# A change to a kernel

A Trainium2 kernel in Tile. Each change is traced through the code before it is run; then its result is given, and at the end why.

## The inputs

From the reference program:

~~~python
kernel_name = 'mk_seq_postln_d2_jaxref_r8_99eb1a'
~~~

The reference program's inputs, by name, type and shape:

~~~text
L0_attn_x: float32 [2, 1024, 128]
L0_attn_Wq: float32 [512, 128]
L0_attn_Wk: float32 [512, 128]
L0_attn_Wv: float32 [1024, 128]
L0_attn_Wg: float32 [1024, 128]
L0_attn_Wo: float32 [128, 1024]
L0_attn_gn_weight: float32 [1024]
L0_attn_gn_bias: float32 [1024]
L0_ffn_norm1_w: float32 [128]
L0_ffn_norm2_w: float32 [128]
L0_ffn_Wq: float32 [128, 128]
L0_ffn_Wdkv: float32 [64, 128]
L0_ffn_Wuk: float32 [128, 64]
L0_ffn_Wuv: float32 [128, 64]
L0_ffn_Wo: float32 [128, 128]
L0_ffn_ln_g: float32 [64]
L0_ffn_ln_b: float32 [64]
L0_ffn_gate_w: float32 [4, 128]
L0_ffn_gate_b: float32 [4]
L0_ffn_W1: float32 [4, 512, 128]
L0_ffn_b1: float32 [4, 512]
L0_ffn_W2: float32 [4, 128, 512]
L0_ffn_b2: float32 [4, 128]
L1_attn_Wq: float32 [128, 128]
L1_attn_bq: float32 [128]
L1_attn_Wk: float32 [128, 128]
L1_attn_bk: float32 [128]
L1_attn_Wv: float32 [128, 128]
L1_attn_bv: float32 [128]
L1_attn_Wo: float32 [128, 128]
L1_ffn_weight: float32 [128, 128]
~~~

## The kernel

This version passes the check below.

~~~python
from contextlib import ExitStack
import concourse.bass as bass
import concourse.tile as tile
from concourse import mybir
from concourse.masks import make_causal_mask, make_identity
from concourse._compat import with_exitstack
F32 = mybir.dt.float32
AF = mybir.ActivationFunctionType
ALU = mybir.AluOpType
AX = mybir.AxisListType
PSUM = bass.MemoryType.PSUM
P = 128
B, T = 2, 1024
BT = 512
NB = T // BT
NC = BT // P
RH, RD, RV = 8, 64, 128
NG, GH, HD = 4, 4, 8
HW = 32
ONE, NEG0, NEG1 = 8, 9, 10
NE, FF = 4, 512
NF = FF // P
NEG = -1.0e9
NH = NG * GH
VW = HD + 1
VN = (NH - 1) * VW + HW
AHEAD = 11
def _columns(*parts):
    at, out = 0, {}
    for name, n in parts:
        out[name] = (at, n)
        at += n
    return out, at
R_CONST, R_CONST_N = _columns(
    ("cs", 2 * T), ("decay", RH * P), ("gq", RH // 2 * P), ("gk", RH), ("gc", RH // 2)
)
R_W, R_W_N = _columns(
    ("wq", 512), ("wqs", 512), ("wk", 512), ("wks", 512), ("wg", 1024), ("wv", 1024), ("wo", 1024)
)
COLS, COLS_N = _columns(
    ("gn_w", RH), ("gn_b", RH), ("norm1", 1), ("norm2", 1), ("ln_g", 1), ("ln_b", 1),
    ("b1", NE * NF), ("bq", NG), ("bk", NG),
    ("one", 1), ("q_first", 1), ("q_last", 1), ("k_first", 1), ("k_last", 1),
)
M_W, M_W_N = _columns(
    ("wq", 512), ("wqs", 512), ("wdkv", 64), ("wo", 128), ("gate", NE), ("w1", NE * FF), ("w2", NE * FF)
)
M_K, M_K_N = _columns(("wuk", 512), ("wuks", 512), ("wuv", 128))
L_W, L_W_N = _columns(("wq", 512), ("wk", 512), ("wv", 128), ("wo", 128), ("wt", 128))
ROWS, ROWS_N = _columns(("b2", NE * P), ("gate_b", NE), ("bv", P))
@with_exitstack
def block_kernel(
    ctx: ExitStack,
    tc: tile.TileContext,
    x: bass.AP,
    r_const: bass.AP,
    r_w: bass.AP,
    cols: bass.AP,
    m_const: bass.AP,
    m_w: bass.AP,
    m_k: bass.AP,
    l_w: bass.AP,
    rows: bass.AP,
    out: bass.AP,
):
    nc = tc.nc
    const = ctx.enter_context(tc.tile_pool(name="const", bufs=1))
    keep = ctx.enter_context(tc.tile_pool(name="keep", bufs=1))
    small = ctx.enter_context(tc.tile_pool(name="small", bufs=4))
    pools = {}
    def open_banks(stack):
        pools["ps"] = stack.enter_context(tc.tile_pool(name="ps", bufs=3, space=PSUM))
        pools["po"] = stack.enter_context(tc.tile_pool(name="po", bufs=2, space=PSUM))
    def wide(name):
        return pools["ps"].tile([P, 2, BT], F32, tag="wide", name=name)
    def bank(name):
        return pools["po"].tile([P, BT], F32, tag="bank", name=name)
    def mm(o, lhsT, rhs, start=True, stop=True):
        nc.tensor.matmul(o, lhsT, rhs, start=start, stop=stop)
    ident = const.tile([P, P], F32, name="ident")
    make_identity(nc, ident)
    causal = const.tile([P, BT], F32, name="causal")
    nc.gpsimd.memset(causal, 0.0)
    make_causal_mask(nc, causal[:, BT - P :], mask_val=-1.0e30)
    nhalf = const.tile([P, 16], F32, name="nhalf")
    nc.gpsimd.memset(nhalf, -0.5)
    ones = const.tile([P, P], F32, name="ones")
    nc.gpsimd.memset(ones, 1.0)
    rank = const.tile([P, NE], F32, name="rank")
    for e in range(NE):
        nc.gpsimd.memset(rank[:, e : e + 1], float(NE - e))
    def dims(j):
        return slice(j * HW, j * HW + HD)
    def dense_rows(j):
        return slice(j * HD * NG, (j + 1) * HD * NG)
    cols_sb = const.tile([P, COLS_N], F32, name="cols_sb")
    nc.scalar.dma_start(out=cols_sb, in_=cols)
    def col(name, i=0, rows_=P):
        at, _ = COLS[name]
        return cols_sb[:rows_, at + i : at + i + 1]
    def rstd(var, n, eps, mult=1.0):
        r = small.tile([P, n], F32, tag=f"rstd{n}", name="rstd")
        nc.gpsimd.tensor_scalar(r, var, mult, eps, ALU.mult, ALU.add)
        nc.gpsimd.tensor_tensor(r, r, nhalf[:, :n], ALU.pow)
        return r
    def moments(parts):
        n = len(parts)
        st = small.tile([P, n, 6], F32, tag=f"st{n}", name="st")
        mv = small.tile([P, n, 2], F32, tag=f"mv{n}", name="mv")
        for i, part in enumerate(parts):
            nc.vector.bn_stats(st[:, i, :], part)
            nc.vector.bn_aggr(mv[:, i, :], st[:, i, :])
        return mv
    def normalize(outs, parts, eps):
        mv = moments(parts)
        r = rstd(mv[:, :, 1], len(parts), eps)
        for i, (o, part) in enumerate(zip(outs, parts)):
            nc.vector.tensor_scalar(
                o, part, mv[:, i, 0:1], r[:, i : i + 1], ALU.subtract, ALU.mult
            )
    x1 = [[keep.tile([P, NC, P], F32, name=f"x1_{b}_{k}") for k in range(NB)] for b in range(B)]
    with ExitStack() as rc:
        rps = rc.enter_context(tc.tile_pool(name="rps", bufs=2, space=PSUM))
        rpo = rc.enter_context(tc.tile_pool(name="rpo", bufs=2, space=PSUM))
        racc = rc.enter_context(tc.tile_pool(name="racc", bufs=1, space=PSUM))
        rconst = rc.enter_context(tc.tile_pool(name="rconst", bufs=1))
        two = rc.enter_context(tc.tile_pool(name="r2", bufs=2))
        x_sb = {}
        def load_x(m):
            t = two.tile([P, NC, P], F32, tag="x", name=f"x_{m}", bufs=3)
            nc.sync.dma_start(
                out=t, in_=x[m * BT : (m + 1) * BT, :].rearrange("(c p) d -> p c d", p=P)
            )
            x_sb[m] = t
        load_x(0)
        rw = {}
        for i, (name, (at, n)) in enumerate(R_W.items()):
            rw[name] = rconst.tile([P, n], F32, name=f"r_{name}")
            (nc.sync, nc.scalar)[i % 2].dma_start(out=rw[name], in_=r_w[:, at : at + n])
            if i == 1:
                cs = rconst.tile([P, 2, T], F32, name="r_cs")
                at, n = R_CONST["cs"]
                cs_in = r_const[:, at : at + n].rearrange("p (a t) -> p a t", a=2)
                nc.gpsimd.dma_start(out=cs[:, :, :P], in_=cs_in[:, :, :P])
                at = n
                rest = rconst.tile([P, R_CONST_N - n], F32, name="r_rest")
                nc.gpsimd.dma_start(out=rest, in_=r_const[:, at:])
                nc.gpsimd.dma_start(out=cs[:, :, P:], in_=cs_in[:, :, P:])
        def load(src, pack, n_rows, engine, prefix):
            got = {}
            for name, (at, n) in pack.items():
                got[name] = const.tile([n_rows, n], F32, name=f"{prefix}_{name}")
                engine.dma_start(out=got[name], in_=src[:, at : at + n])
            return got
        mcs = const.tile([P, 2 * T], F32, name="mcs")
        for j in range(GH):
            nc.sync.dma_start(
                out=mcs[dense_rows(j), :],
                in_=m_const[dims(j), :].unsqueeze(1).to_broadcast([HD, NG, 2 * T]),
            )
        mw = load(m_w, {n: M_W[n] for n in M_W if n not in ("w1", "w2")}, P, nc.sync, "m")
        mk = load(m_k, M_K, 64, nc.sync, "mk")
        lw = load(l_w, L_W, P, nc.sync, "l")
        for got, names in ((mw, ("wq", "wqs")), (mk, ("wuk", "wuks")), (lw, ("wq", "wk"))):
            for name in names:
                full = got[name].rearrange("p (g j w) -> p j w g", j=GH, w=HW)
                dense = const.tile([full.shape[0], P], F32, name=f"dense_{name}_{len(got)}")
                nc.gpsimd.tensor_copy(
                    dense.rearrange("p (j d g) -> p j d g", j=GH, d=HD), full[:, :, :HD, :]
                )
                got[name] = dense
        bias = {}
        for name in ("bq", "bk"):
            at, _ = COLS[name]
            bias[name] = const.tile([P, 1], F32, name=f"dense_{name}")
            for j in range(GH):
                nc.scalar.dma_start(out=bias[name][dense_rows(j), :], in_=cols[dims(j), at : at + NG])
        rowb = const.tile([P, ROWS_N], F32, name="rowb")
        nc.gpsimd.dma_start(out=rowb, in_=rows.partition_broadcast(P))
        def row(name):
            at, n = ROWS[name]
            return rowb[:, at : at + n]
        def const_of(name):
            at, n = R_CONST[name]
            at -= R_CONST["cs"][1]
            return rest[:, at : at + n]
        decay = const_of("decay")
        gq = const_of("gq").rearrange("p (g t) -> p g t", g=RH // 2)
        gk = const_of("gk")
        gc = const_of("gc")
        wo = rw["wo"].rearrange("p (h f) -> p h f", h=RH)
        wv = rconst.tile([P, RH, RV], F32, name="r_wvc")
        def center():
            mean = rconst.tile([P, RH], F32, name="r_mean")
            wv_in = rw["wv"].rearrange("p (h v) -> p h v", h=RH)
            nc.vector.tensor_reduce(mean, wv_in, AX.X, ALU.add)
            nc.vector.tensor_scalar(mean, mean, 1.0 / RV, None, ALU.mult)
            nc.vector.tensor_tensor(
                wv, wv_in, mean.unsqueeze(2).to_broadcast([P, RH, RV]), ALU.subtract
            )
        wv_rows = wv.rearrange("p h v -> p (h v)")
        RG = RH // 2
        n_chunks = B * T // P
        per_seq = T // P
        def rwide(name):
            return rps.tile([P, 2, RG, P], F32, tag="rwide", name=name)
        def rbank(name):
            return rpo.tile([P, BT], F32, tag="rbank", name=name)
        xT, qT, kT, qd, sg, v, res, mv, pout, state, on = ({} for _ in range(11))
        def transpose_x(n):
            m, c = divmod(n, NC)
            if c == 0 and m + 1 < B * NB:
                load_x(m + 1)
            tp = rbank("xT_ps")
            nc.tensor.transpose(tp[:, :P], x_sb[m][:, c, :], ident)
            xT[n] = two.tile([P, P], F32, tag="xT", name="xT", bufs=3)
            nc.scalar.copy(xT[n], tp[:, :P])
        def rotary(n, w, ws, dst, tag):
            pr = rwide("pr")
            for i, name in enumerate((w, ws)):
                for g in range(RG):
                    mm(pr[:, i, g, :], rw[name][:, g * P : (g + 1) * P], xT[n])
            at = n % per_seq * P
            tt = two.tile([P, 2, RG, P], F32, tag="rope", name="rope")
            nc.vector.tensor_tensor(
                tt, pr, cs[:, :, at : at + P].unsqueeze(2).to_broadcast([P, 2, RG, P]), ALU.mult
            )
            dst[n] = two.tile([P, RG, P], F32, tag=tag, name=tag)
            nc.gpsimd.tensor_tensor(dst[n], tt[:, 0], tt[:, 1], ALU.add)
        def decayed_q(n):
            qd[n] = two.tile([P, RG, P], F32, tag="qd", name="qd")
            nc.gpsimd.tensor_tensor(qd[n], qT[n], gq, ALU.mult)
        def gate(n):
            pg = rwide("pg")
            for h in range(RH):
                mm(pg[:, h % 2, h // 2, :], rw["wg"][:, h * P : (h + 1) * P], xT[n])
            sg[n] = two.tile([P, 2, RG, P], F32, tag="sg", name="sg")
            nc.scalar.activation(sg[n], pg, AF.Silu)
        def values(n):
            pv = rwide("pv")
            for i in range(2):
                mm(
                    pv[:, i].rearrange("p g v -> p (g v)"), xT[n],
                    wv_rows[:, i * BT : (i + 1) * BT],
                )
            v[n] = two.tile([P, RH, RV], F32, tag="v", name="v")
            nc.scalar.copy(v[n].rearrange("p h v -> p (h v)"), pv.rearrange("p a g v -> p (a g v)"))
        def opens(n):
            return n % per_seq == 0
        def scores(n):
            psc = rwide("psc")
            for g in range(RG):
                for a in range(2):
                    rws = slice(a * RD, (a + 1) * RD)
                    mm(psc[:, a, g, :], kT[n][rws, g, :], qT[n][rws, g, :])
            sm = two.tile([P, 2, RG, P], F32, tag="sm", name="sm")
            nc.vector.tensor_tensor(
                sm.rearrange("p a g t -> p (a g t)"), psc.rearrange("p a g t -> p (a g t)"),
                decay, ALU.mult,
            )
            pout[n] = racc.tile([P, 2, RG, P], F32, tag="pout", name="pout")
            if not opens(n):
                for g in range(RG):
                    for a in range(2):
                        rws = slice(a * RD, (a + 1) * RD)
                        nc.tensor.matmul(
                            pout[n][:, a, g, :], qd[n][rws, g, :], state[n - 1][rws, g, :],
                            start=g == 0, stop=False, skip_group_check=True,
                        )
            return sm
        def keys_by_token(n):
            pk = rbank("pk")
            for g in range(RG):
                nc.tensor.transpose(pk[:, g * P : (g + 1) * P], kT[n][:, g, :], ident)
            kd = two.tile([P, RH, RD], F32, tag="kd", name="kd")
            nc.vector.tensor_tensor(
                kd,
                pk.rearrange("p (h d) -> p h d", h=RH),
                gk.unsqueeze(2).to_broadcast([P, RH, RD]),
                ALU.mult,
            )
            return kd
        def weighted(n, sm):
            for g in range(RG):
                for a in range(2):
                    nc.tensor.matmul(
                        pout[n][:, a, g, :], sm[:, a, g, :], v[n][:, 2 * g + a, :],
                        start=opens(n) and g == 0, stop=True, skip_group_check=True,
                    )
        def carry(n, kd):
            pst = rbank("pst")
            for h in range(RH):
                g, a = divmod(h, 2)
                mm(pst[a * RD : (a + 1) * RD, g * P : (g + 1) * P], kd[:, h, :], v[n][:, h, :])
            new = two.tile([P, RG, RV], F32, tag="state", name="state")
            flat_new = new.rearrange("p g v -> p (g v)")
            if opens(n):
                nc.vector.tensor_copy(flat_new, pst)
            else:
                old = two.tile([P, RG, RV], F32, tag="old", name="old")
                nc.gpsimd.tensor_tensor(
                    old, state[n - 1], gc.unsqueeze(2).to_broadcast([P, RG, RV]), ALU.mult
                )
                nc.vector.tensor_tensor(flat_new, pst, old.rearrange("p g v -> p (g v)"), ALU.add)
            state[n] = new
        def group_norm(n):
            sq = two.tile([P, 2, RG, P], F32, tag="sq", name="sq")
            nc.scalar.activation(sq, pout[n], AF.Square)
            ss = small.tile([P, RH], F32, tag="ss8", name="ss8")
            nc.vector.tensor_reduce(
                ss, sq.rearrange("p a g v -> p (a g) v"), AX.X, ALU.add
            )
            return rstd(ss, RH, 1e-5, 1.0 / RV)
        def normal(n, r):
            on[n] = two.tile([P, 2, RG, P], F32, tag="on", name="on")
            nc.vector.tensor_tensor(
                on[n], pout[n],
                r.rearrange("p (a g) -> p a g", a=2).unsqueeze(3).to_broadcast([P, 2, RG, P]),
                ALU.mult,
            )
        def gated(n):
            pt = rwide("pt")
            for a in range(2):
                for g in range(RG):
                    nc.tensor.transpose(pt[:, a, g, :], on[n][:, a, g, :], ident)
            og = two.tile([P, 2, RG, P], F32, tag="og", name="og")
            return pt, og
        def affine(n, pt, og, heads):
            for i in heads:
                a, g = divmod(i, RG)
                h = 2 * g + a
                nc.scalar.activation(
                    og[:, a, g, :], pt[:, a, g, :], AF.Identity, bias=col("gn_b", h), scale=col("gn_w", h)
                )
        def output(n, og):
            py = rbank("py")
            for i in range(RH):
                a, g = divmod(i, RG)
                mm(py[:, :P], og[:, a, g, :], wo[:, 2 * g + a, :], start=i == 0, stop=i == RH - 1)
            m, c = divmod(n, NC)
            if c == 0:
                res[m] = two.tile([P, NC, P], F32, tag="res", name="res")
                mv[m] = small.tile([P, NC, 2], F32, tag="mv4", name="mv4")
            nc.vector.tensor_tensor(res[m][:, c, :], py[:, :P], x_sb[m][:, c, :], ALU.add)
            st = small.tile([P, 6], F32, tag="st", name="st")
            nc.vector.bn_stats(st, res[m][:, c, :])
            nc.vector.bn_aggr(mv[m][:, c, :], st)
            return (m, rstd(mv[m][:, :, 1], NC, 1e-5)) if c == NC - 1 else None
        def layer_norm(m, r):
            b, k = divmod(m, NB)
            for c in range(NC):
                nc.vector.tensor_scalar(
                    x1[b][k][:, c, :], res[m][:, c, :], mv[m][:, c, 0:1], r[:, c : c + 1],
                    ALU.subtract, ALU.mult,
                )
        with tc.manual_schedule():
            transpose_x(0)
            rotary(0, "wq", "wqs", qT, "qT")
            rotary(0, "wk", "wks", kT, "kT")
            transpose_x(1)
            decayed_q(0)
            gate(0)
            center()
            values(0)
            block = None
            for n in range(n_chunks + 1):
                now, nxt, before = n < n_chunks, n + 1 < n_chunks, n > 0
                keeps = now and not opens(n + 1)
                if now:
                    sm = scores(n)
                    if keeps:
                        kd = keys_by_token(n)
                if before:
                    pt, og = gated(n - 1)
                    affine(n - 1, pt, og, range(4))
                if now:
                    weighted(n, sm)
                    if keeps:
                        carry(n, kd)
                    r = group_norm(n)
                if nxt:
                    rotary(n + 1, "wq", "wqs", qT, "qT")
                if before:
                    affine(n - 1, pt, og, range(4, RH))
                    nc.vector.tensor_tensor(og, og, sg[n - 1], ALU.mult)
                if n + 2 < n_chunks:
                    transpose_x(n + 2)
                if nxt:
                    rotary(n + 1, "wk", "wks", kT, "kT")
                    decayed_q(n + 1)
                    gate(n + 1)
                if now:
                    normal(n, r)
                if block:
                    layer_norm(*block)
                    block = None
                if before:
                    block = output(n - 1, og)
                if nxt:
                    values(n + 1)
            layer_norm(*block)
    late = ctx.enter_context(tc.tile_pool(name="late", bufs=1))
    for i, name in enumerate(("w1", "w2")):
        at, n = M_W[name]
        mw[name] = late.tile([P, n], F32, name=f"m_{name}")
        (nc.sync, nc.scalar)[i].dma_start(out=mw[name], in_=m_w[:, at : at + n])
    v_aug = [late.tile([P, T // P, VN], F32, name=f"v_aug_{b}") for b in range(B)]
    def v_heads(b):
        return v_aug[b][:, :, : NH * VW].rearrange("p t (h w) -> p t h w", w=VW)
    for b in range(B):
        nc.gpsimd.memset(v_aug[b], 0.0)
        nc.gpsimd.memset(v_heads(b)[:, :, :, HD : HD + 1], 1.0)
    zeros = late.tile([P, T], F32, name="zeros")
    nc.gpsimd.memset(zeros, 0.0)
    m_pad = [late.tile([P, NC, GH, HW], F32, name=f"m_pad_{i}") for i in range(2)]
    for t in m_pad:
        nc.gpsimd.memset(t, 0.0)
    o_tok = [[late.tile([P, NC, P], F32, name=f"o_tok_{b}_{k}") for k in range(NB)] for b in range(B)]
    x2 = [[late.tile([P, NC, P], F32, name=f"x2_{b}_{k}") for k in range(NB)] for b in range(B)]
    def transposed(src, name):
        tp = bank(name)
        for c in range(NC):
            nc.tensor.transpose(tp[:, c * P : (c + 1) * P], src[:, c, :], ident)
        return tp
    def rmsnorm_T(work, src, weight):
        sq = work.tile([P, NC, P], F32, tag="tmp", name="sq")
        nc.gpsimd.tensor_tensor(sq, src, src, ALU.mult)
        ss = small.tile([P, NC], F32, tag="ss", name="ss")
        nc.vector.tensor_reduce(ss, sq, AX.X, ALU.add)
        r = rstd(ss, NC, 1e-6, 1.0 / P)
        xn = work.tile([P, NC, P], F32, tag="xn", name="xn")
        nc.gpsimd.tensor_tensor(xn, src, r.unsqueeze(2).to_broadcast([P, NC, P]), ALU.mult)
        tp = transposed(xn, "xn_ps")
        xnT = work.tile([P, BT], F32, tag="xnT", name="xnT")
        nc.vector.tensor_scalar(xnT, tp, weight, None, ALU.mult)
        return xnT
    def attention(qT, kT, masked, scale):
        stack = ExitStack()
        ring = stack.enter_context(tc.tile_pool(name="ring", bufs=1, space=PSUM))
        work = stack.enter_context(tc.tile_pool(name="awork", bufs=2))
        esp = stack.enter_context(tc.tile_pool(name="es", bufs=3))
        turn = [0]
        def slot(name):
            turn[0] += 1
            return ring.tile([P, BT], F32, tag=f"b{turn[0] % 8}", name=name)
        def hrows(j):
            return slice(j * HW, (j + 1) * HW)
        steps = [(b, k, g) for b in range(B) for k in range(NB) for g in range(NG)]
        s_items, t_items = [], []
        for i, (b, k, g) in enumerate(steps):
            if masked:
                s_items += [(i, c, half, BT) for half in range(k) for c in range(NC)]
                s_items += [(i, c, k, (c + 1) * P) for c in reversed(range(NC))]
                t_items += [(i, kt, max(0, kt * P - k * BT)) for kt in range((k + 1) * NC)]
            else:
                s_items += [(i, c, half, BT) for half in range(NB) for c in range(NC)]
                t_items += [(i, kt, 0) for kt in range(T // P)]
        s_last = {it[0]: n for n, it in enumerate(s_items)}
        t_last = {it[0]: n for n, it in enumerate(t_items)}
        parts, es, sums = {}, {}, {}
        def score(item, heads):
            i, c, half, n = item
            b, k, g = steps[i]
            q, kk = qT[b][:, g, :], kT[b][:, g, :]
            tok = slice(k * BT + c * P, k * BT + (c + 1) * P)
            if i not in parts:
                parts[i] = small.tile([P, NC, GH, NB], F32, tag="parts", name="parts")
            got = []
            for j in heads:
                sc = slot("sc")
                rws = hrows(j)
                mm(sc[:, :n], q[rws, tok], kk[rws, half * BT : half * BT + n])
                got.append((j, sc))
            return got
        def maxima(item, got):
            i, c, half, n = item
            k = steps[i][1]
            for j, sc in got:
                part = parts[i][:, c, j, half : half + 1]
                if masked and half == k:
                    spare = work.tile([P, BT], F32, tag="spare", name="spare")
                    nc.vector.tensor_tensor_reduce(
                        out=spare[:, :n], in0=sc[:, :n], in1=causal[:, BT - n :], scale=1.0,
                        scalar=-3.0e38, op0=ALU.add, op1=ALU.max, accum_out=part,
                    )
                else:
                    nc.vector.tensor_reduce(part, sc[:, :n], AX.X, ALU.max)
        def shifts(i):
            k = steps[i][1]
            n_half = k + 1 if masked else NB
            nc.vector.tensor_reduce(
                m_pad[i % 2][:, :, :, ONE], parts[i][:, :, :, :n_half], AX.X, ALU.max, negate=True
            )
        def enter(i):
            b, k, g = steps[i]
            tp = slot("m_ps")
            src = m_pad[i % 2].rearrange("p c j w -> p c (j w)")
            for c in range(NC):
                nc.tensor.transpose(tp[:, c * P : (c + 1) * P], src[:, c, :], ident)
            blk = qT[b][:, g, k * BT : (k + 1) * BT]
            nc.vector.tensor_tensor(blk, tp, blk, ALU.add)
        def shifted(n_item, heads):
            i, kt, lo = t_items[n_item]
            b, k, g = steps[i]
            q, kk = qT[b][:, g, :], kT[b][:, g, :]
            n = BT - lo
            if n_item not in es:
                es[n_item] = esp.tile([P, GH, BT], F32, tag="es", name="es")
            got = []
            for j in heads:
                sct = slot("sct")
                rws = hrows(j)
                mm(sct[:, :n], kk[rws, kt * P : (kt + 1) * P], q[rws, k * BT + lo : (k + 1) * BT])
                got.append((j, sct))
            return got
        def exps(n_item, got):
            i, kt, lo = t_items[n_item]
            n = BT - lo
            for j, sct in got:
                nc.scalar.activation(es[n_item][:, j, :n], sct[:, :n], AF.Exp, scale=scale)
        def bar(n_item):
            i, kt, lo = t_items[n_item]
            if masked and kt * P >= steps[i][1] * BT:
                d = es[n_item][:, :, :P]
                nc.gpsimd.affine_select(
                    out=d, in_=d, pattern=[[0, GH], [1, P]], compare_op=ALU.is_ge, fill=0.0,
                    base=0, channel_multiplier=-1,
                )
        def product(n_item):
            i, kt, lo = t_items[n_item]
            b, k, g = steps[i]
            acc = slot("acc")
            for j in range(GH):
                at = (g * GH + j) * VW
                mm(acc[hrows(j), lo:], v_aug[b][:, kt, at : at + HW], es[n_item][:, j, : BT - lo])
            if kt == 0:
                sums[i] = work.tile([P, BT], F32, tag="oT", name="oT")
                nc.scalar.copy(sums[i], acc)
            else:
                part = work.tile([P, BT], F32, tag="part", name="part")
                nc.scalar.copy(part[:, lo:], acc[:, lo:])
                nc.gpsimd.tensor_tensor(sums[i][:, lo:], sums[i][:, lo:], part[:, lo:], ALU.add)
        def finish(i):
            b, k, g = steps[i]
            tp = slot("o_ps")
            for c in range(NC):
                nc.tensor.transpose(tp[:, c * P : (c + 1) * P], sums[i][:, c * P : (c + 1) * P], ident)
            tp = tp.rearrange("p (h w) -> p h w", w=HW)
            rec = small.tile([P, NC * GH], F32, tag="rec", name="rec")
            nc.vector.reciprocal(rec, tp[:, :, ONE])
            nc.vector.tensor_tensor(
                o_tok[b][k][:, :, g * GH * HD : (g + 1) * GH * HD].rearrange(
                    "p c (j d) -> p c j d", d=HD
                ),
                tp[:, :, :HD].rearrange("p (c j) d -> p c j d", c=NC),
                rec.rearrange("p (c j) -> p c j", c=NC).unsqueeze(3).to_broadcast([P, NC, GH, HD]),
                ALU.mult,
            )
        n_items = len(s_items)
        with tc.manual_schedule():
            for tick in range(n_items + AHEAD + 4):
                si = tick if tick < n_items else None
                ti = tick - AHEAD if 0 <= tick - AHEAD < n_items else None
                for s_heads, t_heads in (((0, 1), (2, 3)), ((2, 3), (0, 1))):
                    got_s = score(s_items[si], s_heads) if si is not None else ()
                    got_t = shifted(ti, t_heads) if ti is not None else ()
                    if si is not None:
                        maxima(s_items[si], got_s)
                    if ti is not None:
                        exps(ti, got_t)
                if ti is not None:
                    bar(ti)
                if si is not None and s_last[s_items[si][0]] == si:
                    shifts(s_items[si][0])
                ai = tick - AHEAD - 1
                if 0 <= ai < n_items:
                    product(ai)
                si = tick - 1
                if 0 <= si < n_items and s_last[s_items[si][0]] == si:
                    enter(s_items[si][0])
                ai = tick - AHEAD - 3
                if 0 <= ai < n_items and t_last[t_items[ai][0]] == ai:
                    finish(t_items[ai][0])
        stack.close()
    def project(work, src, w, name):
        tp = transposed(src, f"{name}T_ps")
        oT = work.tile([P, BT], F32, tag="oT", name=f"{name}T")
        nc.vector.tensor_copy(oT, tp)
        py = bank(f"{name}_ps")
        for c in range(NC):
            mm(py[:, c * P : (c + 1) * P], oT[:, c * P : (c + 1) * P], w)
        return py
    def flat(t):
        return t.rearrange("p c d -> p (c d)")
    def padding(qT, kT, barred):
        for g in range(NG):
            q, k = qT[:, g, :], kT[:, g, :]
            nc.gpsimd.memset(q, 0.0)
            nc.scalar.activation(k, zeros, AF.Identity, bias=col("one"))
            if barred:
                for t, at, name in (
                    (q, 0, "q_first"), (q, T - 1, "q_last"), (k, 0, "k_first"), (k, T - 1, "k_last"),
                ):
                    nc.gpsimd.tensor_tensor(t[:, at : at + 1], t[:, at : at + 1], col(name), ALU.add)
    def spread(dst, blk, dense):
        for j in range(GH):
            nc.sync.dma_start(out=dst[dims(j), :, blk], in_=dense[dense_rows(j), :])
    def mla_inputs(work, b, qT, kT):
        for k in range(NB):
            blk = slice(k * BT, (k + 1) * BT)
            xnT = rmsnorm_T(work, x1[b][k], col("norm1"))
            if k == 0:
                padding(qT, kT, False)
            pl = bank("pl")
            for c in range(NC):
                mm(pl[:, c * 64 : (c + 1) * 64], xnT[:, c * P : (c + 1) * P], mw["wdkv"])
            lat = work.tile([P, NC, 64], F32, tag="lat", name="lat")
            normalize(
                [lat[:, c, :] for c in range(NC)],
                [pl[:, c * 64 : (c + 1) * 64] for c in range(NC)],
                1e-5,
            )
            tp = bank("lat_ps")
            for c in range(NC):
                nc.tensor.transpose(tp[:64, c * P : (c + 1) * P], lat[:, c, :], ident)
            latT = work.tile([64, BT], F32, tag="latT", name="latT")
            nc.vector.tensor_scalar(
                latT, tp[:64, :], col("ln_g", 0, 64), col("ln_b", 0, 64), ALU.mult, ALU.add
            )
            pv = bank("mpv")
            for c in range(NC):
                mm(pv[:, c * P : (c + 1) * P], latT[:, c * P : (c + 1) * P], mk["wuv"])
            nc.scalar.copy(
                v_heads(b)[:, k * NC : (k + 1) * NC, :, :HD],
                pv.rearrange("p (c h d) -> p c h d", c=NC, d=HD),
            )
            for dst, w, ws, src in (
                (qT, mw["wq"], mw["wqs"], xnT), (kT, mk["wuk"], mk["wuks"], latT)
            ):
                pr = wide("mpr")
                mm(pr[:, 0, :], w, src)
                mm(pr[:, 1, :], ws, src)
                tt = work.tile([P, 2, BT], F32, tag="mrope", name="mrope")
                nc.vector.tensor_tensor(
                    tt, pr, mcs.rearrange("p (a t) -> p a t", a=2)[:, :, blk], ALU.mult
                )
                dense = work.tile([P, BT], F32, tag="dense", name="dense", bufs=4)
                nc.vector.tensor_tensor(dense, tt[:, 0, :], tt[:, 1, :], ALU.add)
                spread(dst, blk, dense)
    def experts(work, b, k, xa):
        xnT = rmsnorm_T(work, xa, col("norm2"))
        pg = bank("pgate")
        for c in range(NC):
            mm(pg[:, c * NE : (c + 1) * NE], xnT[:, c * P : (c + 1) * P], mw["gate"])
        lg = small.tile([P, NC, NE], F32, tag="lg", name="lg")
        nc.vector.tensor_tensor(
            lg,
            pg[:, : NC * NE].rearrange("p (c e) -> p c e", e=NE),
            row("gate_b").unsqueeze(1).to_broadcast([P, NC, NE]),
            ALU.add,
        )
        top = small.tile([P, NC], F32, tag="top", name="top")
        oh = small.tile([P, NC, NE], F32, tag="oh", name="oh")
        top_b = top.unsqueeze(2).to_broadcast([P, NC, NE])
        nc.vector.tensor_reduce(top, lg, AX.X, ALU.max)
        nc.vector.tensor_tensor(oh, lg, top_b, ALU.is_equal)
        nc.vector.tensor_tensor(oh, oh, rank.unsqueeze(1).to_broadcast([P, NC, NE]), ALU.mult)
        top2 = small.tile([P, NC], F32, tag="top2", name="top2")
        nc.vector.tensor_reduce(top2, oh, AX.X, ALU.max)
        nc.vector.tensor_tensor(oh, oh, top2.unsqueeze(2).to_broadcast([P, NC, NE]), ALU.is_equal)
        acc = work.tile([P, NC, P], F32, tag="res", name="moe_acc")
        nc.gpsimd.tensor_tensor(acc, x1[b][k], xa, ALU.add)
        for e in range(NE):
            hT = work.tile([P, NF, BT], F32, tag="hT", name="hT")
            for f in range(0, NF, 2):
                ph = wide("ph")
                for i in range(2):
                    at = e * FF + (f + i) * P
                    mm(ph[:, i, :], mw["w1"][:, at : at + P], xnT)
                bias = [col("b1", e * NF + f + i) for i in range(2)]
                nc.scalar.activation(hT[:, f, :], ph[:, 0, :], AF.Relu, bias=bias[0])
                nc.vector.tensor_scalar(hT[:, f + 1, :], ph[:, 1, :], bias[1], 0.0, ALU.add, ALU.max)
            py = bank("pmoe")
            for c in range(NC):
                for f in range(NF):
                    at = (e * NF + f) * P
                    mm(
                        py[:, c * P : (c + 1) * P], hT[:, f, c * P : (c + 1) * P],
                        mw["w2"][:, at : at + P], start=f == 0, stop=f == NF - 1,
                    )
            ye = work.tile([P, NC, P], F32, tag="tmp", name="ye")
            nc.vector.tensor_tensor(
                ye,
                py.rearrange("p (c d) -> p c d", c=NC),
                row("b2")[:, e * P : (e + 1) * P].unsqueeze(1).to_broadcast([P, NC, P]),
                ALU.add,
            )
            nc.gpsimd.tensor_tensor(ye, ye, oh[:, :, e : e + 1].to_broadcast([P, NC, P]), ALU.mult)
            nc.gpsimd.tensor_tensor(acc, acc, ye, ALU.add)
        normalize(
            [x2[b][k][:, c, :] for c in range(NC)], [acc[:, c, :] for c in range(NC)], 1e-5
        )
    def heads_tiles(pool, name):
        return [pool.tile([P, NG, T], F32, name=f"{name}_{b}") for b in range(B)]
    with ExitStack() as mc:
        qk = mc.enter_context(tc.tile_pool(name="mqk", bufs=1))
        qT, kT = heads_tiles(qk, "mqT"), heads_tiles(qk, "mkT")
        with ExitStack() as ic:
            open_banks(ic)
            work = ic.enter_context(tc.tile_pool(name="mwork", bufs=2))
            for b in range(B):
                mla_inputs(work, b, qT[b], kT[b])
        attention(qT, kT, True, HD**-0.5)
    with ExitStack() as ec:
        open_banks(ec)
        work = ec.enter_context(tc.tile_pool(name="ework", bufs=2))
        for b in range(B):
            for k in range(NB):
                py = project(work, o_tok[b][k], mw["wo"], "mo")
                xa = work.tile([P, NC, P], F32, tag="xa", name="xa")
                nc.vector.tensor_tensor(flat(xa), py, flat(x1[b][k]), ALU.add)
                experts(work, b, k, xa)
    w3 = late.tile([P, P], F32, name="w3")
    below = late.tile([P, P], F32, name="below")
    sc3 = late.tile([P, 3], F32, name="sc3")
    def ternary():
        wt = lw["wt"]
        rs = small.tile([P, 1], F32, tag="rs", name="rs")
        nc.vector.tensor_reduce(rs, wt, AX.X, ALU.add, apply_absolute_value=True)
        pw = bank("pw")
        mm(pw[:, :1], ones, rs)
        nc.vector.tensor_scalar(sc3[:, 0:1], pw[:, :1], 1.0 / (P * P), 1e-5, ALU.mult, ALU.max)
        nc.vector.tensor_scalar(sc3[:, 1:2], sc3[:, 0:1], 0.5, None, ALU.mult)
        nc.vector.tensor_scalar(sc3[:, 2:3], sc3[:, 0:1], -0.5, None, ALU.mult)
        nc.vector.tensor_scalar(w3, wt, sc3[:, 1:2], sc3[:, 0:1], ALU.is_gt, ALU.mult)
        nc.vector.tensor_scalar(below, wt, sc3[:, 2:3], sc3[:, 0:1], ALU.is_lt, ALU.mult)
        nc.vector.tensor_tensor(w3, w3, below, ALU.subtract)
    def attn_inputs(work, b, qT, kT):
        for k in range(NB):
            blk = slice(k * BT, (k + 1) * BT)
            tp = transposed(x2[b][k], "x2_ps")
            x2T = work.tile([P, BT], F32, tag="xnT", name="x2T")
            nc.vector.tensor_copy(x2T, tp)
            if k == 0:
                padding(qT, kT, True)
            pv = bank("lpv")
            for c in range(NC):
                mm(pv[:, c * P : (c + 1) * P], x2T[:, c * P : (c + 1) * P], lw["wv"])
            for c in range(NC):
                nc.vector.tensor_tensor(
                    v_heads(b)[:, k * NC + c, :, :HD],
                    pv[:, c * P : (c + 1) * P].rearrange("p (h d) -> p h d", d=HD),
                    row("bv").rearrange("p (h d) -> p h d", d=HD),
                    ALU.add,
                )
            pr = wide("lpr")
            mm(pr[:, 0, :], lw["wq"], x2T)
            mm(pr[:, 1, :], lw["wk"], x2T)
            for i, (dst, name) in enumerate(((qT, "bq"), (kT, "bk"))):
                dense = work.tile([P, BT], F32, tag="dense", name="dense", bufs=4)
                nc.scalar.activation(dense, pr[:, i, :], AF.Identity, bias=bias[name])
                spread(dst, blk, dense)
    with ExitStack() as ac:
        qk = ac.enter_context(tc.tile_pool(name="lqk", bufs=1))
        qT, kT = heads_tiles(qk, "lqT"), heads_tiles(qk, "lkT")
        with ExitStack() as ic:
            open_banks(ic)
            work = ic.enter_context(tc.tile_pool(name="lwork", bufs=2))
            ternary()
            for b in range(B):
                attn_inputs(work, b, qT[b], kT[b])
        attention(qT, kT, False, HD**-0.5)
    with ExitStack() as oc:
        open_banks(oc)
        work = oc.enter_context(tc.tile_pool(name="owork", bufs=2))
        for b in range(B):
            for k in range(NB):
                py = project(work, o_tok[b][k], lw["wo"], "lo")
                r3 = work.tile([P, NC, P], F32, tag="r3", name="r3")
                nc.vector.tensor_tensor(flat(r3), py, flat(x2[b][k]), ALU.add)
                x3 = work.tile([P, NC, P], F32, tag="x3", name="x3")
                normalize([x3[:, c, :] for c in range(NC)], [r3[:, c, :] for c in range(NC)], 1e-5)
                py = project(work, x3, w3, "lf")
                r4 = work.tile([P, NC, P], F32, tag="r4", name="r4")
                nc.vector.tensor_tensor(flat(r4), py, flat(x3), ALU.add)
                ob = work.tile([P, NC, P], F32, tag="ob", name="ob")
                normalize([ob[:, c, :] for c in range(NC)], [r4[:, c, :] for c in range(NC)], 1e-5)
                at = b * T + k * BT
                nc.sync.dma_start(
                    out=out[at : at + BT, :].rearrange("(c p) d -> p c d", p=P), in_=ob
                )
def _rotary(n_pos, half):
    import numpy as np
    f4 = np.float32
    inv = (f4(1.0) / np.power(f4(10000.0), np.arange(half, dtype=f4) / f4(half))).astype(f4)
    ang = np.arange(n_pos, dtype=f4)[:, None] * inv[None, :]
    return np.cos(ang, dtype=f4), np.sin(ang, dtype=f4)
def _constants():
    import numpy as np
    f4 = np.float32
    c, s = _rotary(T, RD // 2)
    cs = np.zeros((2, RD // 32, 2, 32, T), f4)
    cs[0] = c.T
    cs[1, :, 0] = -s.T
    cs[1, :, 1] = s.T
    cs = cs.reshape(2, P, T).transpose(1, 0, 2)
    gamma = 1.0 - np.exp2(-5.0 - np.arange(RH, dtype=np.float64))
    n = np.arange(P)
    rel = n[None, :] - n[:, None]
    scale = RD**-0.5
    decay = np.where(rel >= 0, gamma[:, None, None] ** np.maximum(rel, 0), 0.0) * scale
    decay = decay.reshape(RH // 2, 2, P, P).transpose(2, 1, 0, 3)
    gq = gamma[:, None] ** (n + 1.0) * scale
    gq = np.broadcast_to(gq.reshape(RH // 2, 2, 1, P), (RH // 2, 2, RD, P))
    gq = gq.reshape(RH // 2, P, P).transpose(1, 0, 2)
    gk = gamma[None, :] ** (P - 1.0 - n)[:, None]
    gc = np.repeat((gamma**P).reshape(RH // 2, 2).T, RD, axis=0)
    r_const = np.concatenate([a.reshape(P, -1).astype(f4) for a in (cs, decay, gq, gk, gc)], axis=1)
    c, s = _rotary(T, HD // 2)
    m = np.zeros((2, GH, HW, T), f4)
    m[0, :, : HD // 2] = m[0, :, HD // 2 : HD] = c.T
    m[1, :, : HD // 2] = -s.T
    m[1, :, HD // 2 : HD] = s.T
    m_const = m.reshape(2, P, T).transpose(1, 0, 2).reshape(P, 2 * T)
    marks = np.zeros((GH, HW, 5), f4)
    marks[:, ONE, 0] = 1.0
    marks[:, NEG0, 1] = 1.0
    marks[:, NEG1, 2] = 1.0
    marks[:, NEG1, 3] = NEG * HD**0.5
    marks[:, NEG0, 4] = NEG * HD**0.5
    return r_const, m_const, marks.reshape(P, 5)
def _laid_out(i):
    import numpy as np
    f4 = np.float32
    def swapped(w, heads):
        return w.reshape(heads, 2, -1, w.shape[1])[:, ::-1].reshape(w.shape)
    def padded(w):
        out = np.zeros((w.shape[0], NG * GH, HW), f4)
        out[:, :, :HD] = w.reshape(w.shape[0], NG * GH, HD)
        return out.reshape(w.shape[0], NG * GH * HW)
    def joined(pack, n, parts):
        out = np.zeros((next(iter(parts.values())).shape[0], n), f4)
        for name, (at, w) in pack.items():
            p = parts[name]
            out[: p.shape[0], at : at + w] = p.reshape(p.shape[0], w)
        return out
    r_const, m_const, marks = _constants()
    a = {k[8:]: v for k, v in i.items() if k.startswith("L0_attn_")}
    m = {k[7:]: v for k, v in i.items() if k.startswith("L0_ffn_")}
    b = {k[8:]: v for k, v in i.items() if k.startswith("L1_attn_")}
    r_w = joined(R_W, R_W_N, {
        "wq": a["Wq"].T, "wqs": swapped(a["Wq"], RH).T, "wk": a["Wk"].T, "wks": swapped(a["Wk"], RH).T,
        "wg": a["Wg"].T, "wv": a["Wv"].T,
        "wo": a["Wo"].T.reshape(RH, P, P).transpose(1, 0, 2),
    })
    m_w = joined(M_W, M_W_N, {
        "wq": padded(m["Wq"].T), "wqs": padded(swapped(m["Wq"], NG * GH).T),
        "wdkv": m["Wdkv"].T, "wo": m["Wo"].T, "gate": m["gate_w"].T,
        "w1": m["W1"].transpose(2, 0, 1),
        "w2": m["W2"].reshape(NE, P, NF, P).transpose(3, 0, 2, 1),
    })
    m_k = joined(M_K, M_K_N, {
        "wuk": padded(m["Wuk"].T), "wuks": padded(swapped(m["Wuk"], NG * GH).T), "wuv": m["Wuv"].T,
    })
    l_w = joined(L_W, L_W_N, {
        "wq": padded(b["Wq"].T), "wk": padded(b["Wk"].T), "wv": b["Wv"].T, "wo": b["Wo"].T,
        "wt": i["L1_ffn_weight"].T,
    })
    cols = joined(COLS, COLS_N, {
        "gn_w": a["gn_weight"].reshape(RH, P).T, "gn_b": a["gn_bias"].reshape(RH, P).T,
        "norm1": m["norm1_w"][:, None], "norm2": m["norm2_w"][:, None],
        "ln_g": m["ln_g"][:, None], "ln_b": m["ln_b"][:, None],
        "b1": m["b1"].reshape(NE * NF, P).T,
        "bq": padded(b["bq"][None]).reshape(NG, P).T, "bk": padded(b["bk"][None]).reshape(NG, P).T,
        "one": marks[:, 0:1], "q_first": marks[:, 1:2], "q_last": marks[:, 2:3],
        "k_first": marks[:, 3:4], "k_last": marks[:, 4:5],
    })
    rows = joined(ROWS, ROWS_N, {
        "b2": m["b2"].reshape(1, -1), "gate_b": m["gate_b"][None], "bv": b["bv"][None],
    })[0]
    return {
        "x": a["x"].reshape(B * T, P), "r_const": r_const, "r_w": r_w, "cols": cols,
        "m_const": m_const, "m_w": m_w, "m_k": m_k, "l_w": l_w, "rows": rows,
    }
def kernel(**inputs):
    import numpy as np
    import concourse.bacc as bacc
    from concourse.bass_utils import run_bass_kernel_spmd
    laid = _laid_out({k: np.asarray(v) for k, v in inputs.items()})
    nc = bacc.Bacc("TRN2", target_bir_lowering=False, num_devices=1)
    arrays, args = {}, []
    for name, a in laid.items():
        arrays[f"in_{name}"] = np.ascontiguousarray(a)
        args.append(nc.dram_tensor(f"in_{name}", a.shape, F32, kind="ExternalInput").ap())
    args.append(nc.dram_tensor("out_0", (B * T, P), F32, kind="ExternalOutput").ap())
    with tile.TileContext(nc) as tc:
        block_kernel(tc, *args)
    r = run_bass_kernel_spmd(nc, [arrays], core_ids=[0])
    return r.results[0]["out_0"].reshape(B, T, P)
~~~

## The check

Each version is built for the chip and then run in the instruction-level simulator with its race detector on. The run must end, and the outputs must be finite and agree with the reference within bounds. A version can fail by a data race, a semaphore race, a deadlock, NaN or inf, wrong values, a read of memory that it has not written, or a refusal by the build. The simulator fills memory that was never written with NaN and refuses most reads of bytes that still belong to an earlier tile. Tile gives a tile its slot at its first write; tiles of one tag take their slots in the order in which the code first writes them, while other ready work may be reordered; a deadlock over slots is found when the kernel is built. The race detector takes semaphore waits and drains, with what follows from them, as order. Queue order serves between TensorE's matmuls and transposes, except in the row-tile case below; on another engine it does not order a compute instruction's write after an earlier compute instruction's read, whatever the distance. It also counts as data races, when nothing orders them, two engines on one PSUM bank and 32-partition quadrant, reads included; two matmuls from different row tiles of one tiling mode into one bank and quadrant; and two Pool instructions in which different Q7 cores both read or both write the same 16 partitions, the cores being counted from each operand's start partition. A wait on an engine's compute instruction covers its earlier compute instructions. Most reads of SBUF or PSUM bytes last written under another tensor's name are refused, padding included.

## Change 1, to the kernel above

~~~diff
--- before.py
+++ after.py
@@ -161,14 +161,6 @@
         mw = load(m_w, {n: M_W[n] for n in M_W if n not in ("w1", "w2")}, P, nc.sync, "m")
         mk = load(m_k, M_K, 64, nc.sync, "mk")
         lw = load(l_w, L_W, P, nc.sync, "l")
-        for got, names in ((mw, ("wq", "wqs")), (mk, ("wuk", "wuks")), (lw, ("wq", "wk"))):
-            for name in names:
-                full = got[name].rearrange("p (g j w) -> p j w g", j=GH, w=HW)
-                dense = const.tile([full.shape[0], P], F32, name=f"dense_{name}_{len(got)}")
-                nc.gpsimd.tensor_copy(
-                    dense.rearrange("p (j d g) -> p j d g", j=GH, d=HD), full[:, :, :HD, :]
-                )
-                got[name] = dense
         bias = {}
         for name in ("bq", "bk"):
             at, _ = COLS[name]
@@ -180,6 +172,15 @@
         def row(name):
             at, n = ROWS[name]
             return rowb[:, at : at + n]
+        def dense_weights():
+            for got, names in ((mw, ("wq", "wqs")), (mk, ("wuk", "wuks")), (lw, ("wq", "wk"))):
+                for name in names:
+                    full = got[name].rearrange("p (g j w) -> p j w g", j=GH, w=HW)
+                    dense = const.tile([full.shape[0], P], F32, name=f"dense_{name}_{len(got)}")
+                    nc.gpsimd.tensor_copy(
+                        dense.rearrange("p (j d g) -> p j d g", j=GH, d=HD), full[:, :, :HD, :]
+                    )
+                    got[name] = dense
         def const_of(name):
             at, n = R_CONST[name]
             at -= R_CONST["cs"][1]
@@ -398,6 +399,8 @@
                     block = output(n - 1, og)
                 if nxt:
                     values(n + 1)
+                if n == 1:
+                    dense_weights()
             layer_norm(*block)
     late = ctx.enter_context(tc.tile_pool(name="late", bufs=1))
     for i, name in enumerate(("w1", "w2")):
~~~

### Trace

1. The diff, in order.
 - Hunk 1 removes the loop that builds six dense weight tiles from the `const` pool (`bufs=1`) with `nc.gpsimd.tensor_copy`. It stood before `bias`, outside any manual schedule.
 - Hunk 2 puts the same loop in a function `dense_weights()`, with shapes, names and indices unchanged.
 - Hunk 3 calls that function at `if n == 1:`, after `values(n + 1)`, inside `with tc.manual_schedule():` of the retention loop.
 - No PSUM bank and no hand-written semaphore is touched. The tags are those of the six `dense_...` tiles.

2. Are the Python names bound in time? `mw`, `mk`, `lw` and `const` are set before the function is called. The closure assigns only `full`, `dense` and items of `got`, so no outer name becomes local. The entries become dense when n = 1 is traced. Their readers are `mla_inputs` (`mw["wq"]`, `mw["wqs"]`, `mk["wuk"]`, `mk["wuks"]`) and `attn_inputs` (`lw["wq"]`, `lw["wk"]`), both traced after the retention block. Every reader therefore sees the dense tile. This closes on `got[name] = dense`.

3. Is each operand legal? `full` is `[P, 4, 32, 4]` for mw and lw, and `[64, 4, 32, 4]` for mk, and `full[:, :, :HD, :]` takes 8 of the 32 columns. The destination `dense.rearrange("p (j d g) -> p j d g", j=GH, d=HD)` is 4·8·4 = 128 columns. Source and destination are both SBUF, which GpSimd may access. The source bytes are written by the DMAs in `load`, under the same tiles. Each dense tile is written over all 128 columns, so no unwritten column reaches a matmul. Legality closes.

4. Does the loop reach n = 1? `n_chunks = B * T // P` = 16, so n runs 0 to 16 and `n == 1` occurs once. Around it on the Pool queue, trip 1 issues the `old` multiply in `carry(1)`, the `rstd` pair in `group_norm(1)`, the rotary adds for chunk 2, `decayed_q(2)`, possibly an `rstd` in `output` (only at c = 3, so not here), and then the six copies. Trip 2 follows with `old` for `carry(2)`, `rstd`, the rotary adds for chunk 3 and `decayed_q(3)`. The Trainium skill describes GpSimd's queue as strict FIFO (the PSUM page, "Engine vs sequencer instructions"): an instruction that waits at its head holds everything behind it.

5. What names do the six tiles get? The name is `f"dense_{name}_{len(got)}"`.
 - `mw` holds M_W without w1 and w2: wq, wqs, wdkv, wo, gate, so its length is 5. The names are `dense_wq_5` and `dense_wqs_5`.
 - `mk` holds wuk, wuks, wuv, so its length is 3. The names are `dense_wuk_3` and `dense_wuks_3`.
 - `lw` holds wq, wk, wv, wo, wt, so its length is 5. The names are `dense_wq_5` and `dense_wk_5`.
 Replacing an entry does not change a length. So `dense_wq_5` occurs twice, as the first and the fifth tile.

6. Do two tiles of one name share a slot? No `tag=` is given, so the tag is the default, taken from the name. The default cannot be the Python variable `dense` alone: all six would then share one slot, and `mla_inputs` for b = 1 reads wq again after wqs has been read for b = 0, which no order of single-slot tenants allows. The passing version therefore has tags per explicit name. Elsewhere, repeated names such as `"sq"`, `"rstd"` and `"oT"` carry an explicit tag. The first and fifth tiles thus share the single slot of tag `dense_wq_5` in a `bufs=1` pool.

7. When is the first tenant released? A release depends on all accessors of the tile. For mw's dense wq these are its copy and `mm(pr[:, 0, :], w, src)` in `mla_inputs`, four times in all (b = 0, 1 and k = 0, 1). The fifth copy, lw's wq, cannot get its slot until the matmul of b = 1, k = 1 has been placed and has completed.

8. How did the passing version live with this? There the copy stood outside the manual schedule. The scheduler could leave the fifth copy pending while other ready Pool work went ahead, and place it after the MLA projections. Its reader in `attn_inputs` comes later still, so a valid order exists.

9. Does a valid order exist after the change? The copy is now traced inside `tc.manual_schedule()`, which keeps the order written. On Pool, the fifth copy precedes trip 2's Pool work. Following the need backwards from the slot:
 - the last reader, MLA with b = 1, k = 1, needs `xnT` from `rmsnorm_T(work, x1[1][1], ...)`;
 - `x1[1][1]` is written by the final `layer_norm(*block)` after trip 16;
 - that needs `rstd(mv[m][:, :, 1], NC, 1e-5)`, which is Pool work, and the chunks 3 to 15, whose `qT` and `kT` come from `nc.gpsimd.tensor_tensor(dst[n], ...)`;
 - those Pool instructions stand behind the fifth copy.
 The copy waits for the release, and the release waits for work behind the copy. Even the b = 0 readers need `x1[0][0]`, written by the `layer_norm` of block 0, which is finished only after chunk 3 and so also lies behind the copy.

10. Could the manual block let the copy slip out past its end? The body of `manual_schedule` is not printed. Its use here, with hand-interleaved issue of `affine`, `rotary` and `weighted`, makes sense only as a fixed order. If it did allow reordering, the copy would drift as before and step 9 would not bite. That is the only gap left in the argument.

11. The remaining places. The first four copies take fresh tags: `dense_wq_5` for the first time, `dense_wqs_5`, `dense_wuk_3` and `dense_wuks_3`. Their inputs arrive by DMAs that wait on nothing in the loop, so they go through. The sixth, `dense_wk_5`, is fresh too, but stands behind the fifth. Space is unchanged, since the same tags at the same sizes lie in the same pool. Between Pool copies and matmuls Tile sets the waits, so no race arises from the move.

12. Weighing. One fault is found: the second tenant of `dense_wq_5` is demanded in a fixed order before the first tenant's readers can run. It is met when the build assigns slots, before any simulation, and it holds for every order the manual schedule permits. The forecast is a deadlock over slots found at build, with the doubt of step 10 as the main way to a pass.

Verdict before the run: it deadlocks (chance of passing: 9 in 100).

### Result

The version deadlocked.

~~~text
DeadlockException: Deadlock detected!
Tile x_3_1122 (needed by I-1123, InstDMACopy from kernel.py::131) is waiting for a slot of tag 'x' of pool 'r2' (bufs=3); all of that tag's slots are held by x_0_105, x_1_172, x_2_563.
Tile dense_wq_5_472 (needed by I-473, InstTensorCopy from kernel.py::180) is waiting for a slot of tag 'dense_wq_5' (without tag= or offset=, a tile's tag is its name) of pool 'const' (bufs=1); all of that tag's slots are held by dense_wq_5_464.
Tile pg_584 (needed by I-585, InstMatmult from kernel.py::79) is waiting for a slot of tag 'rwide' of pool 'rps' (bufs=2); all of that tag's slots are held by pr_545, pr_569.
If the tiles on a line above must be live at the same time, raise bufs= for their tag or give some of them another tag.
  line 899, in kernel: with tile.TileContext(nc) as tc:
~~~

## Trying a fix

Steps 5, 6 and 9 found this fault: `dense_wq_5_472` is the fifth copy, and `dense_wq_5_464` the first tenant in `const` (`bufs=1`). The `x` and `rwide` lines likely follow from it. The repair has to give the two `wq` tiles different names.

~~~diff
--- before.py
+++ after.py
@@ -177,5 +177,5 @@
                 for name in names:
                     full = got[name].rearrange("p (g j w) -> p j w g", j=GH, w=HW)
-                    dense = const.tile([full.shape[0], P], F32, name=f"dense_{name}_{len(got)}")
+                    dense = const.tile([full.shape[0], P], F32, name=f"dense_{name}_{names[-1]}")
                     nc.gpsimd.tensor_copy(
                         dense.rearrange("p (j d g) -> p j d g", j=GH, d=HD), full[:, :, :HD, :]
~~~

The last entry of each tuple is `wqs`, `wuks` or `wk`, so six distinct names give six slots, and no copy waits for an MLA reader. The new slot adds 512 bytes per partition. The attention phase holds the most, roughly 194 KiB by recount against about 208 KiB usable. The copies then wait only for weight DMAs, which need nothing from the loop. A hidden second fault is the remaining, small risk. Chance of passing: 93 in 100.

The patched version passed the check.

The pass confirms that separate slots remove the deadlock; the patched version was not run on a chip. It cures the fault for the check: all six copies stay at `if n == 1:`, no order is added, and only 512 bytes per partition are given up. "The repair has to give the two `wq` tiles different names" is too strict: distinct `tag=` values would also separate them. The estimate near 194 KiB was not printed by the run.

## Why change 1 failed

The deciding rule is printed in the message: without `tag=` or `offset=`, a tile's tag is its name. A second tile of that tag in a `bufs=1` pool waits for the release of the first, and a fixed order can put the work which that release needs behind the wait. Before the change the same names stood outside the manual schedule, where the fifth copy could be ordered after the MLA reads.

On a chip. The build stops while the instructions are being ordered, so no program exists and nothing reaches a chip.

The trace in hindsight. The forecast was right. Steps 5, 6, 7 and 9 decided it, and they hold.

Step 6 argued the default tag from the passing code; the message now states it. Step 10 left open whether the unprinted `manual_schedule` lets the copy slip out; the result shows that it did not. Step 8, on how the earlier version escaped, rested on the scheduler's freedom outside that block; its pass agrees, but the order it used is not printed. Step 2 says that the closure assigns only `full`, `dense` and items of `got`, so that no outer name becomes local. Its `for` lines also bind `got`, `names` and `name`, which are local to the function. This does no harm, since each is bound there before it is read. The trace named no second fault, and the patched version passed with only the names changed.

To carry over. When tile allocations move into a manually scheduled block, work out the tag of each, which without `tag=` or `offset=` is its name, and expand every computed name. Where more tiles share a tag than it has `bufs`, check that the last use of the tile whose slot is needed does not wait for work that the fixed order puts behind the later tile's first write.
